# Staging of the ten key, value and query weight tiles at the start of the cross-attention stage

A Trainium2 kernel in raw Bass, reviewed for correctness before it was run.

## The reference

~~~python
import numpy as np
import jax
import jax.numpy as jnp
def _softmax(x, axis=-1):
    return jax.nn.softmax(x, axis=axis)
def _gelu(x):
    return jax.nn.gelu(x, approximate=True)
def _silu(x):
    return jax.nn.silu(x)
def _sigmoid(x):
    return jax.nn.sigmoid(x)
def _layernorm(x, axis=-1, eps=1e-05):
    m = jnp.mean(x, axis=axis, keepdims=True)
    v = jnp.var(x, axis=axis, keepdims=True)
    return (x - m) / jnp.sqrt(v + eps)
def _scatter_add(tgt, idx, src, axis=0):
    return tgt.at[idx].add(src)
def _segment_sum(src, seg, n):
    return jax.ops.segment_sum(src, seg, n)
kernel_name = 'mk_decoder_preln_d1_seqx_r2_96012c'
def setup_inputs(seed: int=0):
    np.random.seed(seed)
    _w = jnp.asarray
    def _rec_inputs():
        import jax
        import jax.numpy as jnp
        _rk = jax.random.key(seed)
        x = -0.0003929 + 0.9999 * jax.random.normal(jax.random.fold_in(_rk, 1), (8, 512, 512), jnp.float32)
        _lenS = 512 - jax.random.randint(jax.random.fold_in(_rk, 7), (8,), 0, max(1, 512 // 4) + 1, jnp.int32)
        _lenS2 = 512 - jax.random.randint(jax.random.fold_in(_rk, 8), (8,), 0, max(1, 512 // 4) + 1, jnp.int32)
        _ctx_768P = jax.random.normal(jax.random.fold_in(_rk, 11), (8, 16, 384), jnp.float32)
        _ctx_768c = jax.random.dirichlet(jax.random.fold_in(_rk, 511), 0.3 * jnp.ones((16,), jnp.float32), (8, 512))
        _ctx_768t = jnp.einsum('bsk,bkd->bsd', _ctx_768c, _ctx_768P)
        _ctx_768t = _ctx_768t * jax.lax.rsqrt(jnp.mean(jnp.square(_ctx_768t)) + 1e-12) * 0.953939
        ctx_768 = 0.00095986 + 0.999812 * (_ctx_768t + 0.3 * jax.random.normal(jax.random.fold_in(_rk, 611), (8, 512, 384), jnp.float32))
        _validS = jnp.arange(512)[None, :] < _lenS[:, None]
        _validS2 = jnp.arange(512)[None, :] < _lenS2[:, None]
        _causal = jnp.tril(jnp.ones((512, 512), dtype=bool))
        mask_BxS2_bf1 = jnp.ones((8, 512), dtype=bool)
        return (x, ctx_768, mask_BxS2_bf1)
    x, ctx_768, mask_BxS2_bf1 = _rec_inputs()
    def _L0_attn_setup():
        import jax, jax.numpy as jnp
        import numpy as np
        NUM_HEADS = 16
        HIDDEN = 512
        ATTN_DIM = 64
        HEAD_OUT = 64
        OUT_DIM = 512
        BATCH, SEQ = (2, 1024)
        def _split_heads(y, h):
            b, s, _ = y.shape
            return y.reshape(b, s, h, -1).transpose(0, 2, 1, 3)
        key = jax.random.key(seed)
        ks = jax.random.split(key, 9)
        s_in = 1.0 / np.sqrt(HIDDEN)
        s_o = 1.0 / np.sqrt(NUM_HEADS * HEAD_OUT)
        return {'x': jax.random.normal(ks[0], (BATCH, SEQ, HIDDEN), dtype=jnp.float32), 'Wq': jax.random.uniform(ks[1], (HIDDEN, NUM_HEADS * ATTN_DIM), jnp.float32, -s_in, s_in), 'bq': jax.random.uniform(ks[2], (NUM_HEADS * ATTN_DIM,), jnp.float32, -s_in, s_in), 'Wk': jax.random.uniform(ks[3], (HIDDEN, NUM_HEADS * ATTN_DIM), jnp.float32, -s_in, s_in), 'bk': jax.random.uniform(ks[4], (NUM_HEADS * ATTN_DIM,), jnp.float32, -s_in, s_in), 'Wv': jax.random.uniform(ks[5], (HIDDEN, NUM_HEADS * HEAD_OUT), jnp.float32, -s_in, s_in), 'bv': jax.random.uniform(ks[6], (HIDDEN, NUM_HEADS * HEAD_OUT)[1:], jnp.float32, -s_in, s_in), 'Wo': jax.random.uniform(ks[7], (NUM_HEADS * HEAD_OUT, OUT_DIM), jnp.float32, -s_o, s_o), 'bo': jax.random.uniform(ks[8], (OUT_DIM,), jnp.float32, -s_o, s_o)}
    _L0_attn_all = _L0_attn_setup()
    _L0_attn_in = {k: v for k, v in _L0_attn_all.items() if k in ('Wq', 'bq', 'Wk', 'bk', 'Wv', 'bv', 'Wo', 'bo')}
    del _L0_attn_all
    def _L0_xattn_setup():
        import jax, jax.numpy as jnp
        import numpy as np
        DIM = 512
        CTX_DIM = 384
        HEADS = 16
        key = jax.random.key(seed)
        ks = jax.random.split(key, 7)
        B, N, M = (4, 2048, 128)
        x = jax.random.normal(ks[0], (B, N, DIM), dtype=jnp.float32)
        context = jax.random.normal(ks[1], (B, M, CTX_DIM), dtype=jnp.float32)
        context_mask = jnp.ones((B, M), dtype=bool)
        s_d = 1.0 / np.sqrt(DIM)
        s_c = 1.0 / np.sqrt(CTX_DIM)
        Wq = jax.random.normal(ks[2], (DIM, DIM), dtype=jnp.float32) * s_d
        Wk = jax.random.normal(ks[3], (CTX_DIM, DIM), dtype=jnp.float32) * s_c
        Wv = jax.random.normal(ks[4], (CTX_DIM, DIM), dtype=jnp.float32) * s_c
        Wo = jax.random.normal(ks[5], (DIM, DIM), dtype=jnp.float32) * s_d
        return {'x': x, 'context': context, 'context_mask': context_mask, 'Wq': Wq, 'Wk': Wk, 'Wv': Wv, 'Wo': Wo}
    _L0_xattn_all = _L0_xattn_setup()
    _L0_xattn_in = {k: v for k, v in _L0_xattn_all.items() if k in ('Wq', 'Wk', 'Wv', 'Wo')}
    del _L0_xattn_all
    def _L0_ffn_setup():
        import jax, jax.numpy as jnp
        import numpy as np
        BLOCK = 32
        W_BITS = 4
        ACT_BITS = 16
        def act_qdq(x):
            qmax = 2.0 ** (ACT_BITS - 1) - 1.0
            scale = jnp.maximum(jnp.max(jnp.abs(x)) / qmax, 1e-12)
            return jnp.clip(jnp.round(x / scale), -qmax - 1.0, qmax) * scale
        def fixed_qdq_u16(x):
            scale = 1.0 / 65536.0
            return jnp.clip(jnp.round(x / scale), 0.0, 65535.0) * scale
        def lpbq_dequant(w):
            O, I = w.shape
            qmax = 2.0 ** (W_BITS - 1) - 1.0
            wb = w.reshape(O, I // BLOCK, BLOCK)
            s = jnp.maximum(jnp.max(jnp.abs(wb), axis=-1, keepdims=True) / qmax, 1e-12)
            wq = jnp.clip(jnp.round(wb / s), -qmax - 1.0, qmax) * s
            return wq.reshape(O, I)
        key = jax.random.key(seed)
        k1, k2, k3, k4 = jax.random.split(key, 4)
        B, S, H, I = (2, 2048, 512, 1536)
        x = jax.random.normal(k1, (B, S, H), jnp.float32)
        w_gate = jax.random.normal(k2, (I, H), jnp.float32) * 0.02
        w_up = jax.random.normal(k3, (I, H), jnp.float32) * 0.02
        w_down = jax.random.normal(k4, (H, I), jnp.float32) * 0.02
        return {'x': x, 'w_gate': w_gate, 'w_up': w_up, 'w_down': w_down}
    _L0_ffn_all = _L0_ffn_setup()
    _L0_ffn_in = {k: v for k, v in _L0_ffn_all.items() if k in ('w_gate', 'w_up', 'w_down')}
    del _L0_ffn_all
    return {'x': x, 'ctx_768': ctx_768, 'mask_BxS2_bf1': mask_BxS2_bf1, 'L0_attn_Wq': _L0_attn_in['Wq'], 'L0_attn_bq': _L0_attn_in['bq'], 'L0_attn_Wk': _L0_attn_in['Wk'], 'L0_attn_bk': _L0_attn_in['bk'], 'L0_attn_Wv': _L0_attn_in['Wv'], 'L0_attn_bv': _L0_attn_in['bv'], 'L0_attn_Wo': _L0_attn_in['Wo'], 'L0_attn_bo': _L0_attn_in['bo'], 'L0_xattn_Wq': _L0_xattn_in['Wq'], 'L0_xattn_Wk': _L0_xattn_in['Wk'], 'L0_xattn_Wv': _L0_xattn_in['Wv'], 'L0_xattn_Wo': _L0_xattn_in['Wo'], 'L0_ffn_w_gate': _L0_ffn_in['w_gate'], 'L0_ffn_w_up': _L0_ffn_in['w_up'], 'L0_ffn_w_down': _L0_ffn_in['w_down']}
def reference(x, ctx_768, mask_BxS2_bf1, L0_attn_Wq, L0_attn_bq, L0_attn_Wk, L0_attn_bk, L0_attn_Wv, L0_attn_bv, L0_attn_Wo, L0_attn_bo, L0_xattn_Wq, L0_xattn_Wk, L0_xattn_Wv, L0_xattn_Wo, L0_ffn_w_gate, L0_ffn_w_up, L0_ffn_w_down):
    import jax
    import jax.numpy as jnp
    def _L0_attn_ref(x, Wq, bq, Wk, bk, Wv, bv, Wo, bo):
        import jax, jax.numpy as jnp
        import numpy as np
        NUM_HEADS = 16
        HIDDEN = 512
        ATTN_DIM = 64
        HEAD_OUT = 64
        OUT_DIM = 512
        BATCH, SEQ = (2, 1024)
        def _split_heads(y, h):
            b, s, _ = y.shape
            return y.reshape(b, s, h, -1).transpose(0, 2, 1, 3)
        h = NUM_HEADS
        q = _split_heads(x @ Wq + bq, h)
        k = _split_heads(x @ Wk + bk, h)
        v = _split_heads(x @ Wv + bv, h)
        scale = 1.0 / jnp.sqrt(jnp.float32(ATTN_DIM))
        pattern = jnp.einsum('bhid,bhjd->bhij', k, q) * scale
        prob = jax.nn.softmax(pattern, axis=-2)
        out = jnp.einsum('bhis,bhid->bhsd', prob, v)
        b, _, s, dv = out.shape
        concat = out.transpose(0, 2, 1, 3).reshape(b, s, h * dv)
        return concat @ Wo + bo
    def _L0_xattn_ref(x, context, context_mask, Wq, Wk, Wv, Wo):
        import jax, jax.numpy as jnp
        import numpy as np
        DIM = 512
        CTX_DIM = 384
        HEADS = 16
        B, N, _ = x.shape
        M = context.shape[1]
        hd = DIM // HEADS
        scale = hd ** (-0.5)
        q = (x @ Wq).reshape(B, N, HEADS, hd).transpose(0, 2, 1, 3)
        k = (context @ Wk).reshape(B, M, HEADS, hd).transpose(0, 2, 1, 3)
        v = (context @ Wv).reshape(B, M, HEADS, hd).transpose(0, 2, 1, 3)
        scores = jnp.einsum('bhid,bhjd->bhij', q, k) * scale
        max_neg = -jnp.finfo(scores.dtype).max
        scores = jnp.where(context_mask[:, None, None, :], scores, max_neg)
        attn = jax.nn.softmax(scores, axis=-1)
        out = jnp.einsum('bhij,bhjd->bhid', attn, v)
        out = out.transpose(0, 2, 1, 3).reshape(B, N, DIM)
        return out @ Wo
    def _L0_ffn_ref(x, w_gate, w_up, w_down):
        import jax, jax.numpy as jnp
        import numpy as np
        BLOCK = 32
        W_BITS = 4
        ACT_BITS = 16
        def act_qdq(x):
            qmax = 2.0 ** (ACT_BITS - 1) - 1.0
            scale = jnp.maximum(jnp.max(jnp.abs(x)) / qmax, 1e-12)
            return jnp.clip(jnp.round(x / scale), -qmax - 1.0, qmax) * scale
        def fixed_qdq_u16(x):
            scale = 1.0 / 65536.0
            return jnp.clip(jnp.round(x / scale), 0.0, 65535.0) * scale
        def lpbq_dequant(w):
            O, I = w.shape
            qmax = 2.0 ** (W_BITS - 1) - 1.0
            wb = w.reshape(O, I // BLOCK, BLOCK)
            s = jnp.maximum(jnp.max(jnp.abs(wb), axis=-1, keepdims=True) / qmax, 1e-12)
            wq = jnp.clip(jnp.round(wb / s), -qmax - 1.0, qmax) * s
            return wq.reshape(O, I)
        x = act_qdq(x)
        up = act_qdq(x @ lpbq_dequant(w_up).T)
        gate = act_qdq(x @ lpbq_dequant(w_gate).T)
        sig = fixed_qdq_u16(jax.nn.sigmoid(gate))
        gate = act_qdq(gate * sig)
        o = act_qdq(gate * up)
        return o @ lpbq_dequant(w_down).T
    x = x + _L0_attn_ref(_layernorm(x, axis=-1), L0_attn_Wq, L0_attn_bq, L0_attn_Wk, L0_attn_bk, L0_attn_Wv, L0_attn_bv, L0_attn_Wo, L0_attn_bo)
    x = x + _L0_xattn_ref(_layernorm(x, axis=-1), ctx_768, mask_BxS2_bf1, L0_xattn_Wq, L0_xattn_Wk, L0_xattn_Wv, L0_xattn_Wo)
    x = x + _L0_ffn_ref(_layernorm(x, axis=-1), L0_ffn_w_gate, L0_ffn_w_up, L0_ffn_w_down)
    return x
_drawn_inputs = setup_inputs
def setup_inputs(seed=0):
    import zlib
    import numpy as np
    out = dict(_drawn_inputs(seed))
    spreads = {}
    factors = {'L0_attn_Wq': 8.0,
     'L0_attn_bq': 8.0,
     'L0_attn_Wk': 8.0,
     'L0_attn_bk': 64.0,
     'L0_attn_Wv': 3.863,
     'L0_attn_bv': 3.966,
     'L0_attn_Wo': 2.849,
     'L0_attn_bo': 11.436}
    for name, (base, spread) in spreads.items():
        noise = np.random.default_rng([zlib.crc32(name.encode()), seed]).standard_normal(out[name].shape)
        drawn = base * np.exp(spread * noise) if base else spread * noise
        out[name] = jnp.asarray(drawn.astype(out[name].dtype))
    for name, factor in factors.items():
        out[name] = (out[name] * factor).astype(out[name].dtype)
    return out
~~~

## The kernel before

This version passed the check below.

Parts that the change does not touch are left out, as marked.

~~~python
from contextlib import ExitStack
import concourse.bass as bass
from concourse import mybir
F32 = mybir.dt.float32
F32R = mybir.dt.float32r
I16 = mybir.dt.int16
U16 = mybir.dt.uint16
U8 = mybir.dt.uint8
ALU = mybir.AluOpType
ACT = mybir.ActivationFunctionType
AX_X = mybir.AxisListType.X
AX_XY = mybir.AxisListType.XY
RMAX = bass.bass_isa.ReduceOp.max
P = 128
B, S, D, CD = 8, 512, 512, 384
T = B * S
DK = D // P
CK = CD // P
NT = S // P
NH = 16
HB = B // 2
HD = 64
HP = NH // 2
XD = D // NH
XG = D // P
FF = 1536
FT = FF // P
CTX_TILES = D // P
BLK = 32
EPS = 1e-5
QMAX = 32767.0
WQMAX = 7.0
ONES = 3
BIG = float(2.0 ** 100)
class Space:
# ... lines 36 to 38 left out
    def sb(self, name, shape, dt=F32):
        return self.ctx.enter_context(self.nc.sbuf_tensor(f"{self.tag}_{name}", shape, dt))
    def ps(self, name, shape, dt=F32):
        return self.ctx.enter_context(self.nc.psum_tensor(f"{self.tag}_{name}", shape, dt))
    def sem(self, name):
        self.sems.append(self.nc.alloc_semaphore(f"{self.tag}_{name}"))
# ... lines 45 to 50 left out
class Dequant:
    STEPS = 6
# ... lines 53 to 100 left out
def self_attention_stage(nc, env):
# ... lines 102 to 104 left out
    KM, QM, VM = 0, 1, 2
    SCALE = HD ** -0.5
    N = B * HP
    LAST = N - HP
    DONE = LAST // HP * NT
    U = 8
    own = (slice(0, HD), slice(HD, P))
    other = (slice(HD, P), slice(0, HD))
    TR, AV, ER = 5, 6, 3
    EMPTY = (2, 6)
    PLAN = {True: {KM: (3, 3, 3, 3), QM: (0, 0, 0, 0, 6, 6), VM: (0, 0, 0, 0, 0, 0, 6, 6)},
            False: {KM: (5, 5, 2), QM: (0, 0, 3, 5, 4), VM: (0, 0, 0, 0, 0, 6, 6)}}
    with ExitStack() as ctx:
# ... lines 118 to 240 left out
        flat = lambda tile: tile.rearrange("p k t -> p (k t)")
        tail_raw = [flat(w_raw[:, m]) for m in range(3)] + [wo_raw[:, :], xr[:, 0], xr[:, 1], on[:, 0], on[:, 1]]
        tail_low = [(xh if p < DK else xl)[:, 0, p % DK] for p in range(HP)]
        tail_high = [flat(w[:, p // 6, p % 6 // 2, p % 2]) for p in range(HP)]
# ... lines 245 to 249 left out
        tail_xol = [xol[:, 0], xol[:, 1], ol[:, 0:DK], ol[:, DK:2 * DK]]
        block = ctx.enter_context(nc.Block())
        rows = lambda j: slice(j * P, (j + 1) * P)
        def out_weights(s, t):
# ... lines 254 to 268 left out
        def _(e):
            def load_raw(n):
                if n:
                    e.wait_ge(dve_w, 3 * n)
                for m in range(3):
                    e.dma_start(w_raw[:, m], weights[m][n]).then_inc(w_in, 16)
            def load_out_weights(k):
                if k:
                    e.wait_ge(dve_wo, k)
                e.dma_start(wo_raw[:, :], env["Wo"][k * P:(k + 1) * P, :]).then_inc(wo_in, 16)
            def store_split(n):
                e.wait_ge(act_w, 3 * n + 3)
                e.wait_ge(dve_w, 3 * n + 3)
                e.dma_start(wsp[n], f32(w[:, n % 2])).then_inc(w_out[n % 2], 16)
            def load_split(n):
# ... lines 284 to 377 left out
        def _(e):
            def split_weights(n, m):
                e.wait_ge(w_in, 48 * n + 48)
                if n >= 2:
                    e.wait_ge(pe_v, n - 1)
                    e.wait_ge(w_out[n % 2], 16 * (n // 2))
                nc.scalar.activation(w[:, n % 2, m, 0], w_raw[:, m], ACT.Copy,
                                     scale=SCALE if m == QM else 1.0).then_inc(act_w, 1)
            def split_out_weights(k):
                e.wait_ge(wo_in, 16 * k + 16)
# ... lines 388 to 412 left out
            def exponent(u):
                e.wait_ge(dve_mx, u + 1)
                if u >= U:
                    e.wait_ge(pe_tr, NT * ((u - U) // NT) + NT)
                nc.scalar.activation(ex[:, u % U], st[:, u % 2], ACT.Exp, bias=nm[:, u % U:u % U + 1],
                                     accum_out=sums[:, u % U:u % U + 1]).then_inc(act_ex, 1)
            def high_exponent(v):
# ... lines 420 to 498 left out
        def _(e):
            def split_weights(n, m):
                e.wait_ge(act_w, 3 * n + m + 1)
                if m == QM:
                    nc.vector.scalar_tensor_tensor(w[:, n % 2, m, 1], w_raw[:, m], SCALE, f32(w[:, n % 2, m, 0]),
                                                   ALU.mult, ALU.subtract).then_inc(dve_w, 1)
                else:
                    nc.vector.tensor_tensor(w[:, n % 2, m, 1], w_raw[:, m], f32(w[:, n % 2, m, 0]),
                                            ALU.subtract).then_inc(dve_w, 1)
            def split_out_weights(k):
                e.wait_ge(act_wo, k + 1)
# ... lines 510 to 683 left out
        def _(e):
# ... lines 685 to 690 left out
            def divide(u):
                e.wait_ge(dve_rs, u + 1)
                nc.gpsimd.tensor_scalar(ex[:, u % U], ex[:, u % U], rs[:, u % U:u % U + 1], 1.0,
                                        ALU.mult, ALU.mult).then_inc(pool_n, 1)
            def low_heads(j):
# ... lines 696 to 735 left out
        def _(e):
# ... lines 737 to 765 left out
            def start_projection(n, m):
                if m == KM:
                    if n < HP:
                        e.wait_ge(act_w, 3 * n + KM + 1)
                        e.wait_ge(dve_w, 3 * n + KM + 1)
                    else:
                        e.wait_ge(w_back[n % 2], 16 * ((n - HP) // 2) + 16)
# ... lines 773 to 777 left out
                elif m == QM:
                    if n < HP:
                        e.wait_ge(act_w, 3 * n + QM + 1)
                        e.wait_ge(dve_w, 3 * n + QM + 1)
                    if n:
                        e.wait_ge(act_va, n)
                        e.wait_ge(dve_vb, n)
                else:
                    if n < HP:
                        e.wait_ge(act_w, 3 * n + VM + 1)
                        e.wait_ge(dve_w, 3 * n + VM + 1)
                    e.wait_ge(act_k, 2 * n + 2)
                    e.wait_ge(dve_k, 2 * n + 2)
# ... lines 791 to 811 left out
            def turn(v):
# ... lines 813 to 817 left out
                for qt in range(NT):
                    last = nc.tensor.transpose(tr[:, v % 2, rows(qt)], ex[:, (first + qt) % U, rows(kt)], ident[:, :])
                last.then_inc(pe_tr, 1)
            def product(v):
# ... lines 822 to 870 left out
            for G, s, t in slots():
# ... lines 872 to 875 left out
                if s + 1 < N:
                    plan = PLAN[out_tile(s, 0) is not None]
                    for m, done in ((KM, pe_k), (QM, pe_q), (VM, pe_v)):
                        count = plan[m][t] if t < len(plan[m]) else 0
                        if count and not any(plan[m][:t]):
                            work[m] = start_projection(s + 1, m)
                        for _ in range(count):
                            last = next(work[m])
                        if count and t == len(plan[m]) - 1:
                            last.then_inc(done, 1)
                if t < 4 and out_tile(s, 0) is not None:
# ... lines 887 to 916 left out
def mask_stage(nc, env):
    with ExitStack() as ctx:
        sp = Space(nc, ctx, "mk")
        mask_u8 = sp.sb("mask_u8", [B, S], U8)
# ... lines 921 to 924 left out
        mask_out = sp.sem("mask_out")
        block = ctx.enter_context(nc.Block())
        @block.sync
        def _(e):
# ... lines 929 to 939 left out
def cross_attention_and_feed_forward_stage(nc, env):
    ident, ident_r, mhalf = env["ident"], env["ident_r"], env["minus_half"]
    c_raw, c_sums = env["c_raw"], env["c_sums"]
    SCALE = XD ** -0.5
    HS = 4
    U = HS * NT
    N = B * XG
    LM, LA, AV = 2, 8, 4
    EX, EL, RING = 5, 4, 3
    VW = 2 * XD + 2
    SW = NH * S // P
    OT = CTX_TILES
    TILES = B * NT
    RAW, SUM, XR = 3, 3, 6
    WO_AT = (1, 2, 6, 7)
    FIRST, LAST = -9, TILES + 3
    OUT_AT, OUT_PITCH = U * (N - 2) - 6, 4
    OUT_AFTER = FIRST - (OUT_AT - U * N - LA - AV) // OUT_PITCH
    MR = 3 * XD
    STACKS = 16 * 7
    KPASS, QPASS = (3, 3, 3), (0, 0, 0, 3, 3, 3, 3)
    VPASS = ((0, 0, 0, 0, 0, 0, 0, 3, 2, 2, 2), (0, 0, 0, 0, 0, 0, 0, 0, 0, 0, 0, 0, 3, 2, 2, 2))
    ORDER = (0, 1, 2, 6, 7, 8, 9, 3, 4, 5)
    HIGH = ("act", "pool", "act", "dve", "act", "pool", "act", "act")
    LOW = ("pool", "dve", "pool", "dve", "pool", "dve", "pool", "dve")
    xsc, gsc, usc, ssc = env["x_scale"], env["gate_scale"], env["up_scale"], env["silu_scale"]
    u_weights = [env[f"w_{name}"].rearrange("(j p) h -> j p h", p=P) for name in ("gate", "up")]
    HALF = HB * S
    W2 = 2 * S
    PIECES = T // W2
    BANKS = 4
    ROUNDS = 2 * FT
    AHEAD = 3
    EVEN, SPARE = 16, 128
    osc = env["prod_scale"]
    DRING, DR = 8, 4
    TOTAL = FT * PIECES
    LOADED = TOTAL - PIECES
    HT = D // P
    EACH = TOTAL // HT
    QUADS = FT // 4
    FCHUNKS = FT * B
    w_down = env["w_down"].rearrange("(j p) i -> j p i", p=P)
    x2_rows = env["x2"].rearrange("(g n p) d -> g p n d", n=NT, p=P)
    y_rows = env["out"].rearrange("(g n p) d -> g p n d", n=NT, p=P)
    def nth(table, engine, a):
        return sum(1 for i in range(a + 1) if table[i % len(table)] == engine)
    with ExitStack() as ctx:
        sp, su, sd = (Space(nc, ctx, name) for name in ("ca", "gu", "md"))
        with ExitStack() as life:
            hold = lambda name, shape, dt=F32: life.enter_context(nc.sbuf_tensor(f"ca_{name}", shape, dt))
            ex = hold("ex", [P, EX, S])
            eh = hold("eh", [P, EL, S], F32R)
            el = hold("el", [P, EL, S], F32R)
            negm = hold("negm", [P, 2, NT, HS], F32R)
            mrow = hold("mrow", [HS, S], F32R)
            osb = hold("osb", [VW, HS, S])
            sums = hold("sums", [P, SW])
            rec = hold("rec", [P, SW])
            rec_hi = hold("rec_hi", [P, SW], F32R)
            rec_lo = hold("rec_lo", [P, SW], F32R)
            vc1 = hold("vc1", [P, NT, NH, VW], F32R)
            hold("even", [P, EVEN])
            with ExitStack() as early:
                old = lambda name, shape, dt=F32: early.enter_context(nc.sbuf_tensor(f"ca_{name}", shape, dt))
                q4 = old("q4", [P, RING, HS, S], F32R)
                k4 = old("k4", [P, RING, HS, S], F32R)
                vc0 = old("vc0", [P, NT, NH, VW], F32R)
                w_hi = old("w_hi", [P, 10, D], F32R)
                w_lo = old("w_lo", [P, 10, D], F32R)
                cr = old("cr", [P, NT, CD])
                xq = old("xq", [P, 2, DK, S], F32R)
                xc = old("xc", [P, 2, CK, S], F32R)
                maskb = old("maskb", [P, S])
                qh = old("qh", [P, S], F32R)
                ql = old("ql", [P, S], F32R)
                km = old("km", [P, S])
                kh = old("kh", [P, S], F32R)
                kl = old("kl", [P, S], F32R)
            vc = (vc0, vc1)
            with ExitStack() as later:
                new = lambda name, shape, dt=F32: later.enter_context(nc.sbuf_tensor(f"ca_{name}", shape, dt))
# ... lines 1022 to 1039 left out
            bank = lambda name, shape: life.enter_context(nc.psum_tensor(f"ca_{name}", shape, F32))
# ... lines 1041 to 1046 left out
        with ExitStack() as life:
            gate = lambda name, shape, dt=F32: life.enter_context(nc.sbuf_tensor(f"gu_{name}", shape, dt))
            gate_bank = lambda name, shape: life.enter_context(nc.psum_tensor(f"gu_{name}", shape, F32))
            u_w_raw = gate("w_raw", [P, 2, D])
            wd = gate("wd", [P, 2, D])
            u_w_hi = gate("w_hi", [P, 2, DK, P], F32R)
            u_w_lo = gate("w_lo", [P, 2, DK, P], F32R)
            deq = Dequant(nc, gate, D, dve_q)
            qi = gate("qi", [P, 2, DK, S], I16)
# ... lines 1056 to 1072 left out
        with ExitStack() as life:
            down = lambda name, shape, dt=F32: life.enter_context(nc.sbuf_tensor(f"md_{name}", shape, dt))
# ... lines 1075 to 1086 left out
            db = down("b", [P, DRING, W2])
            d_w_hi = down("w_hi", [P, FT, D], F32R)
            d_w_lo = down("w_lo", [P, FT, D], F32R)
            with ExitStack() as first_half:
                half = lambda name, shape, dt=F32: first_half.enter_context(nc.sbuf_tensor(f"md_{name}", shape, dt))
                d_w_raw = half("w_raw", [P, FF])
                d_deq = Dequant(nc, half, FF, d_dve_q)
                half("below_g", [P, 112])
# ... lines 1095 to 1099 left out
            d_acc = life.enter_context(nc.psum_tensor("md_acc", [P, 2, NT, D], F32))
        c2, c3 = c23[:, 0, 0:1], c23[:, 1, 0:1]
        u_w_in = [su.sem(f"w_in{i}") for i in range(2)]
        u_pe_tr = su.sem("pe_tr")
        act_wh = su.sem("act_wh")
        dve_wl = su.sem("dve_wl")
        u_pe_acc = su.sem("pe_acc")
        act_ev = su.sem("act_ev")
        u_dve_mx = su.sem("dve_mx")
        u_out = [su.sem(f"out{i}") for i in range(2)]
        g_in = [su.sem(f"g_in{i}") for i in range(PIECES)]
        c_done = su.sem("c_done")
        act_gq = su.sem("act_gq")
        act_sg = su.sem("act_sg")
        dve_silu = su.sem("dve_silu")
        g_out = [su.sem(f"g_out{i}") for i in range(PIECES)]
        x_scale, g_scale = ScaleSteps(nc, su, xsc), ScaleSteps(nc, su, gsc)
        ab_in = [sd.sem(f"ab_in{i}") for i in range(DRING)]
        act_q = sd.sem("act_q")
        dve_pm = sd.sem("dve_pm")
        d_w_in = sd.sem("w_in")
        d_pe_tr = sd.sem("pe_tr")
        d_act_wh = sd.sem("act_wh")
        d_dve_wl = sd.sem("dve_wl")
        act_dq = sd.sem("act_dq")
        dve_oq = sd.sem("dve_oq")
        act_oh2 = sd.sem("act_oh")
        dve_ol2 = sd.sem("dve_ol")
        pe_ck = sd.sem("pe_ck")
        xb_in = [sd.sem(f"xb_in{i}") for i in range(2)]
        dve_y = sd.sem("dve_y")
        y_out = [sd.sem(f"y_out{i}") for i in range(2)]
        s_scale, u_scale, o_scale = (ScaleSteps(nc, sd, sc) for sc in (ssc, usc, osc))
        w_in = [sp.sem(f"w_in{i}") for i in range(EX)]
        act_w = sp.sem("act_w")
        dve_w = sp.sem("dve_w")
        ones_set = sp.sem("ones_set")
        cr_in = [sp.sem(f"cr_in{i}") for i in range(NT)]
        xq_in = [sp.sem(f"xq_in{i}") for i in range(2)]
        maskb_in = sp.sem("maskb_in")
        pe_ct = sp.sem("pe_ct")
        act_ch = sp.sem("act_ch")
        dve_cl = sp.sem("dve_cl")
        pe_k = sp.sem("pe_k")
        pe_q = sp.sem("pe_q")
        pe_v = sp.sem("pe_v")
        dve_km = sp.sem("dve_km")
        act_kh = sp.sem("act_kh")
        pool_kl = sp.sem("pool_kl")
        act_qh = sp.sem("act_qh")
        dve_ql = sp.sem("dve_ql")
        act_vh = sp.sem("act_vh")
        dve_vl = sp.sem("dve_vl")
        stacked = [sp.sem(f"stacked{r}") for r in range(RING)]
        pe_mx = sp.sem("pe_mx")
        dve_mx = sp.sem("dve_mx")
        pe_mr = sp.sem("pe_mr")
        act_mr = sp.sem("act_mr")
        mr_in = [sp.sem(f"mr_in{r}") for r in range(RING)]
        pe_st = sp.sem("pe_st")
        act_ex = sp.sem("act_ex")
        high_done = {x: sp.sem(f"{x}_eh") for x in ("act", "dve", "pool")}
# ... lines 1162 to 1187 left out
        dve_am = sp.sem("dve_am")
        block = ctx.enter_context(nc.Block())
        cols = lambda i: slice(i * P, (i + 1) * P)
        xs = env["ctx"].rearrange("(n p) d -> n p d", p=P)
        def columns(tile, n):
            if CK <= n < 2 * CK:
                return tile
            return tile.rearrange("p (g j d) -> p g d j", j=HS, d=XD)
        def split_columns(tile, n):
            if CK <= n < 2 * CK:
                return tile
# ... lines 1199 to 1214 left out
        xs_out = env["x2"].rearrange("(j p) d -> j p d", p=P)
        wo = env["Wo2"].rearrange("(k p) n -> k p n", p=P)
        CHUNKS = OT * B
        is_chunk = lambda n: 0 <= n < CHUNKS
        is_tile = lambda j: 0 <= j < TILES
        acc = lambda j: pj[:, 1] if j % 2 else mx[:, 0]
        pt = lambda j: ms if j % 2 else mx[:, 1]
        rows_at = lambda tile, g: tile[:, g * S:(g + 1) * S].rearrange("h (c w) -> h c w", w=SW)
        def out_slot(G):
            i = FIRST + (G - OUT_AT) // OUT_PITCH
            return i if G >= OUT_AT and (G - OUT_AT) % OUT_PITCH == 0 and i < OUT_AFTER else None
        def batch_sums(s, t, at):
            return s // XG - 1 if t == at and s % XG == 1 and 0 < s // XG else None
        turned = d_acc[:, 1]
        tokens = lambda b: (slice(None), slice(None), slice(b * S, (b + 1) * S))
        def piece(m):
            return (m // PIECES - 1) % FT, m % PIECES
        def down_columns(j, q):
            return (slice(None), slice(4 * q, 4 * q + 4), slice(j * P, (j + 1) * P))
        def gate_at(j, n):
            return env["gate"][j, :, n * W2:(n + 1) * W2]
        @block.sync
        def _(e):
            tiles = [(env[n].rearrange("(k p) n -> k p n", p=P), k)
                     for n, kk in (("Wk2", CK), ("Wv2", CK), ("Wq2", DK)) for k in range(kk)]
            def load_weights(i):
                w, k = tiles[ORDER[i]]
                if i >= EX:
                    e.wait_ge(dve_w, i - EX + 1)
                e.dma_start(ex[:, i % EX], w[k]).then_inc(w_in[i % EX], 16)
            def load_context(j):
                if j >= NT:
                    e.wait_ge(pe_ct, j - NT + 1)
                e.dma_start(cr[:, j % NT], xs[j]).then_inc(cr_in[j % NT], 16)
            def load_x(b, part):
                if b:
                    e.wait_ge(pe_q, XG * b)
                e.dma_start(f32(xq[:, part]), env["xn2_lo" if part else "xn2_hi"][:, :, b * S:(b + 1) * S]
                            ).then_inc(xq_in[part], 16)
            def load_mask(b):
                if b:
                    e.wait_ge(dve_km, XG * b)
                e.dma_start(maskb[:, :], env["mask_f"][b:b + 1, :].partition_broadcast(P)).then_inc(maskb_in, 16)
            def stack(n, tile, src, part):
                e.dma_start(f32(tile[part * XD:(part + 1) * XD, n % RING]), f32(src[:, :])
                            ).then_inc(stacked[n % RING], 16)
            def stack_keys(n):
                r = n % RING
                if n >= RING:
                    e.wait_ge(pe_st, U * (n - RING) + U)
                e.dma_start(f32(k4[MR:MR + 1, r]), env["mask_n"][n // XG:n // XG + 1, :].partition_broadcast(HS)).then_inc(stacked[r], 16)
                e.wait_ge(act_kh, n + 1)
                stack(n, k4, kh, 0)
                stack(n, k4, kh, 1)
                e.wait_ge(pool_kl, n + 1)
                stack(n, k4, kl, 2)
            def stack_queries(n):
# ... lines 1272 to 1298 left out
            def load_out_weights(k):
# ... lines 1300 to 1303 left out
                if k >= 2:
                    e.wait_ge(dve_w, len(ORDER) + k - 1)
                e.dma_start(wo_raw[:, k % 2], wo[k]).then_inc(wo_in[k % 2], 16)
            def load_chunk(n):
# ... lines 1308 to 1446 left out
            for u in range(XR):
                e.wait_ge(x2_out[u], 16 * len(range(u, TILES, XR)))
            for r in range(ROUNDS):
                j = r - FT
# ... lines 1451 to 1482 left out
        def _(e):
# ... lines 1484 to 1505 left out
            def exponent(a):
                e.wait_ge(pe_st, a + 1)
                if a >= EX:
                    wait_low(e, a - EX)
                elif a == 0:
                    e.wait_ge(dve_w, len(ORDER))
                nc.scalar.activation(ex[:, a % EX], st[:, a % 2], ACT.Exp, scale=SCALE).then_inc(act_ex, 1)
            def high_exponent(a):
                if HIGH[a % 8] != "act":
                    return
                e.wait_ge(act_ex, a + 1)
                if a >= EL:
                    e.wait_ge(pe_av, a - EL + 1)
                nc.scalar.activation(eh[:, a % EL], ex[:, a % EX], ACT.Copy).then_inc(high_done["act"], 1)
            def out_rows(n, j):
                e.wait_ge(pe_av, U * n + NT * j + NT)
# ... lines 1522 to 1555 left out
            def out_work(i):
                if i in (24, 30):
                    u_high_weights((i - 24) // 6)
                if i - FIRST in WO_AT:
                    k = WO_AT.index(i - FIRST)
                    e.wait_ge(wo_in[k % 2], 16 * (k // 2) + 16)
                    nc.scalar.activation(wo_hi[:, k], wo_raw[:, k % 2], ACT.Copy).then_inc(act_w, 1)
                if i == OUT_AFTER + 5:
                    high_reciprocals(B - 1)
                n, j = i + 4, i - 2
                if is_tile(j):
                    e.wait_ge(pool_rs, 2 * j + 2)
                    if j >= 2:
                        e.wait_ge(pe_tr, j - 1)
                        e.wait_ge(dve_am, j - 1)
                    nc.scalar.activation(xn[:, j % 2], x2[:, j % XR], ACT.Identity, scale=rstd[:, j % 4:j % 4 + 1],
                                         bias=shift[:, j % 4:j % 4 + 1]).then_inc(act_xn, 1)
                if is_chunk(n):
                    g = n // OT
                    e.wait_ge(dve_o, n + 1)
                    if g >= 2:
                        e.wait_ge(pe_acc, NT * (g - 1))
                    nc.scalar.activation(oh[:, g % 2, n % OT], osum[:, n % SUM], ACT.Copy).then_inc(act_oh, 1)
                if is_tile(j - 1):
                    j -= 1
                    e.wait_ge(pe_tr, j + 1)
                    if j == 0:
                        e.wait_ge(pe_st, U * N)
                    nc.scalar.activation(xn3[:, :, cols(j)], pt(j).rearrange("p (k t) -> p k t", t=P),
                                         ACT.Copy).then_inc(act_xo, 1)
            for i, n in enumerate(ORDER):
                if i < NT:
                    high_context(i)
                e.wait_ge(w_in[i % EX], 16 * (i // EX) + 16)
                nc.scalar.activation(split_columns(w_hi[:, n], n), columns(ex[:, i % EX], n), ACT.Copy).then_inc(act_w, 1)
            for G, s, t in slots():
                n = s + 2
                j = emptied(t)
                if j is not None:
                    m = s if t == LA + NT + AV else s - 1
                    if 0 <= m < N:
                        out_rows(m, j)
                if t == 4 and 0 <= s < N:
                    max_row(s)
                if t == 11 and value_tile(s, 0) is not None:
                    high_value(value_tile(s, 0))
                if t == 0 and value_tile(s - 1, 1) is not None:
                    high_value(value_tile(s - 1, 1))
                if t % 2 == 0 and context_tile(s, t - 1) is not None:
                    high_context(context_tile(s, t - 1))
                a = G - LA
                if 0 <= a - 1 < U * N:
                    high_exponent(a - 1)
                if 0 <= a < U * N:
                    exponent(a)
                if t == 4 and n < N:
                    high_key(n)
                if t == 7 and n < N:
                    high_query(n)
                if batch_sums(s, t, 6) is not None:
                    high_reciprocals(batch_sums(s, t, 6))
                if out_slot(G) is not None:
# ... lines 1618 to 1689 left out
        def _(e):
# ... lines 1691 to 1716 left out
            def high_exponent(a):
# ... lines 1718 to 1720 left out
                if a >= EL:
                    e.wait_ge(pe_av, a - EL + 1)
                nc.vector.tensor_copy(eh[:, a % EL], ex[:, a % EX]).then_inc(high_done["dve"], 1)
            def low_exponent(a):
                if LOW[a % 8] != "dve":
                    return
                wait_high(e, a)
                nc.vector.tensor_tensor(el[:, a % EL], ex[:, a % EX], f32(eh[:, a % EL]),
                                        ALU.subtract).then_inc(low_done["dve"], 1)
            def reciprocals(b):
# ... lines 1731 to 1737 left out
            def u_weights_tile(r):
# ... lines 1739 to 1741 left out
                deq.tile(e, u_w_raw[:, r % 2], wd[:, r % 2], r % 2, deq.STEPS * r)
# ... lines 1743 to 1770 left out
            def out_work(i):
# ... lines 1772 to 1778 left out
                if i - FIRST - 1 in WO_AT:
                    k = WO_AT.index(i - FIRST - 1)
                    e.wait_ge(act_w, len(ORDER) + k + 1)
                    nc.vector.tensor_tensor(wo_lo[:, k], wo_raw[:, k % 2], f32(wo_hi[:, k]),
                                            ALU.subtract).then_inc(dve_w, 1)
                if i == OUT_AFTER + 4:
                    reciprocals(B - 1)
# ... lines 1786 to 1796 left out
                    nc.vector.tensor_tensor(x2[:, j % XR], acc(j), x2[:, j % XR], ALU.add).then_inc(dve_x2, 1)
                n = i + 3
                if is_chunk(n):
                    e.wait_ge(act_oh, n + 1)
                    nc.vector.tensor_tensor(ol[:, n // OT % 2, n % OT], osum[:, n % SUM],
                                            f32(oh[:, n // OT % 2, n % OT]), ALU.subtract).then_inc(dve_ol, 1)
                if is_tile(j):
                    e.wait_ge(dve_x2, j + 1)
                    nc.vector.bn_stats(stats[:, j % 2], x2[:, j % XR]).then_inc(dve_st, 1)
                if is_tile(j):
                    e.wait_ge(dve_st, 3 * j + 1)
                    nc.vector.bn_aggr(mv[:, j % 4], stats[:, j % 2]).then_inc(dve_st, 1)
                if is_tile(j - 1):
                    m = j - 1
                    e.wait_ge(act_xn, m + 1)
                    nc.vector.tensor_reduce(env["xn3_max"][:, m:m + 1], xn[:, m % 2], AX_X, ALU.max,
                                            apply_absolute_value=True).then_inc(dve_am, 1)
                if is_tile(j):
                    e.wait_ge(dve_st, 3 * j + 2)
                    nc.vector.tensor_scalar(ve[:, j % 4:j % 4 + 1], mv[:, j % 4, 1:2], EPS, None,
                                            ALU.add).then_inc(dve_st, 1)
            nc.vector.memset(f32(vc0[:, :, :, 2 * XD:VW]), 1.0).then_inc(ones_set, 1)
            nc.vector.memset(f32(vc1[:, :, :, 2 * XD:VW]), 1.0).then_inc(ones_set, 1)
            for i, n in enumerate(ORDER):
                if i < NT:
                    low_context(i)
                e.wait_ge(act_w, i + 1)
                nc.vector.tensor_tensor(split_columns(w_lo[:, n], n), columns(ex[:, i % EX], n),
                                        f32(split_columns(w_hi[:, n], n)), ALU.subtract).then_inc(dve_w, 1)
            for G, s, t in slots():
                n = s + 2
                m = G + U - LM - 1
                if 0 <= m < U * N and m % 2 == 0:
                    maxima(m)
                if t == 11 and value_tile(s, 0) is not None:
                    low_value(value_tile(s, 0))
                if t == 0 and value_tile(s - 1, 1) is not None:
                    low_value(value_tile(s - 1, 1))
                if t % 2 == 0 and context_tile(s, t - 1) is not None:
                    low_context(context_tile(s, t - 1))
                a = G - LA
                if 0 <= a - 1 < U * N:
                    high_exponent(a - 1)
                if 0 <= a - 2 < U * N:
                    low_exponent(a - 2)
                if t == 3 and n < N:
                    masked_key(n)
                if t == 8 and n < N:
                    low_query(n)
                if batch_sums(s, t, 5) is not None:
                    reciprocals(batch_sums(s, t, 5))
                if batch_sums(s, t, 8) is not None:
                    low_reciprocals(batch_sums(s, t, 8))
                if out_slot(G) is not None:
                    out_work(out_slot(G))
# ... lines 1852 to 1947 left out
        def _(e):
# ... lines 1949 to 1953 left out
            def high_exponent(a):
# ... lines 1955 to 1957 left out
                if a >= EL:
                    e.wait_ge(pe_av, a - EL + 1)
                nc.gpsimd.tensor_scalar(eh[:, a % EL], ex[:, a % EX], 1.0, 1.0, ALU.mult,
                                        ALU.mult).then_inc(high_done["pool"], 1)
            def low_exponent(a):
                if LOW[a % 8] != "pool":
                    return
                wait_high(e, a)
                nc.gpsimd.tensor_tensor(el[:, a % EL], ex[:, a % EX], f32(eh[:, a % EL]),
                                        ALU.subtract).then_inc(low_done["pool"], 1)
            def selector():
# ... lines 1969 to 2022 left out
        def _(e):
# ... lines 2024 to 2041 left out
            def key_projection(n):
# ... lines 2043 to 2045 left out
                if n == 0:
                    e.wait_ge(dve_w, CK)
                if n:
                    e.wait_ge(dve_km, n)
                for i, (w, part) in enumerate(((w_hi, 0), (w_lo, 0), (w_hi, 1))):
                    for k in range(CK):
                        yield nc.tensor.matmul(pj[:, 0], w[:, k, cols(n % XG)], xc[:, part, k],
                                               start=(i == 0 and k == 0), stop=(i == 2 and k == CK - 1))
            def query_projection(n):
                b, g = n // XG, n % XG
                if n == 0:
                    e.wait_ge(dve_w, CK + DK)
                if n:
                    e.wait_ge(dve_ql, n)
                for i, (w, part) in enumerate(((w_hi, 0), (w_lo, 0), (w_hi, 1))):
                    if g == 0 and i != 1:
                        e.wait_ge(xq_in[part], 16 * b + 16)
# ... lines 2063 to 2065 left out
            def value_projection(j):
                bank_free()
                if j == 0:
                    e.wait_ge(dve_w, len(ORDER))
                kt = j % NT
                for i, (part, w) in enumerate(((0, w_hi), (0, w_lo), (1, w_hi))):
                    for k in range(CK):
                        yield nc.tensor.matmul(ms[:, :], xc[:, part, k, cols(kt)], w[:, CK + k],
# ... lines 2074 to 2110 left out
            def out_product(i):
                g, c = i // NT, i % NT
                if i == 0:
                    e.wait_ge(dve_w, len(ORDER) + OT)
                    e.wait_ge(dve_mx, U * N)
                if i >= 2:
# ... lines 2117 to 2173 left out
            for G, s, t in slots():
# ... lines 2175 to 2182 left out
                if n < N:
# ... lines 2184 to 2187 left out
                    for name, plan, done in (("k", KPASS, pe_k), ("q", QPASS, pe_q)):
                        for _ in range(plan[t] if t < len(plan) else 0):
                            last = next(work[name])
                        if t == len(plan) - 1:
                            last.then_inc(done, 1)
                for i, plan in enumerate(VPASS):
                    if value_tile(s, i) is None or t >= len(plan) or not plan[t]:
                        continue
                    if not any(plan[:t]):
                        work["v"] = value_projection(value_tile(s, i))
                    for _ in range(plan[t]):
                        last = next(work["v"])
                    if t == len(plan) - 1:
                        last.then_inc(pe_v, 1)
                        issued["value"] += 1
# ... lines 2203 to 2245 left out
class Scale:
    def __init__(self, sp, name, columns):
        self.partial = sp.sb(f"{name}_max", [P, columns])
        self.name = name
        self.columns = columns
        self.row = sp.sb(f"{name}_row", [P, 1])
        self.all = sp.sb(f"{name}_all", [P, 1])
        self.scale = sp.sb(f"{name}_scale", [P, 1])
        self.inverse = sp.sb(f"{name}_inv", [P, 1])
def setup_stage(nc, env, ctx):
# ... lines 2256 to 2258 left out
    env["minus_half"] = mhalf = sp.sb("minus_half", [P, 8])
    for name, columns in (("x", T // P), ("gate", 2 * FT), ("up", 2 * FT), ("silu", 4 * FT), ("prod", 4 * FT)):
        env[f"{name}_scale"] = Scale(sp, name, columns)
    env["xn3_max"] = env["x_scale"].partial
    made = sp.sem("made")
    with nc.Block() as block:
        @block.gpsimd
        def _(e):
# ... lines 2267 to 2275 left out
_INS = ["x", "ctx_768", "mask_BxS2_bf1", "L0_attn_Wq", "L0_attn_bq", "L0_attn_Wk", "L0_attn_bk", "L0_attn_Wv",
        "L0_attn_bv", "L0_attn_Wo", "L0_attn_bo", "L0_xattn_Wq", "L0_xattn_Wk", "L0_xattn_Wv", "L0_xattn_Wo",
        "L0_ffn_w_gate", "L0_ffn_w_up", "L0_ffn_w_down"]
_ENV = ["x", "ctx", "mask", "Wq", "bq", "Wk", "bk", "Wv", "bv", "Wo", "bo", "Wq2", "Wk2", "Wv2", "Wo2",
        "w_gate", "w_up", "w_down"]
def decoder_layer(nc, args, out):
# ... lines 2282 to 2285 left out
    for name, shape in (("o_raw", [HP, P, T]), ("w_split", [HP, P, 3, 2, DK, P]),
# ... lines 2287 to 2291 left out
        env[name] = nc.dram_tensor(name, shape, F32, kind="Internal").ap()
    with ExitStack() as ctx:
        setup_stage(nc, env, ctx)
        mask_stage(nc, env)
        self_attention_stage(nc, env)
        cross_attention_and_feed_forward_stage(nc, env)
def kernel(**inputs):
    import numpy as _np
    import concourse.bacc as _bacc
    from concourse import mybir as _mybir
    from concourse.bass_utils import run_bass_kernel_spmd as _run
    nc = _bacc.Bacc("TRN2", target_bir_lowering=False, num_devices=1)
    arrays, args = {}, []
    for name in _INS:
# ... lines 2306 to 2309 left out
        args.append(nc.dram_tensor(f"in_{name}_dram", a.shape, _mybir.dt.from_np(a.dtype), kind="ExternalInput").ap())
    out = nc.dram_tensor("out_0_dram", (B, S, D), _mybir.dt.from_np(_np.dtype("float32")), kind="ExternalOutput").ap()
# ... lines 2312 to 2315 left out
~~~

## The change

The ten raw weight tiles of cross attention used to pass through the five-slot `ex` ring, so the second five loads waited for the vector engine to finish splitting the first five. The change gives the last five tiles their own staging tensor `w_raw`, laid over memory that `eh` and `el` use only later, so that it costs no SBUF. All ten loads can then be issued at once, and the high and low splits read from the list `raw`.

~~~diff
--- before.py
+++ after.py
@@ -988,8 +988,10 @@
         sp, su, sd = (Space(nc, ctx, name) for name in ("ca", "gu", "md"))
         with ExitStack() as life:
             hold = lambda name, shape, dt=F32: life.enter_context(nc.sbuf_tensor(f"ca_{name}", shape, dt))
             ex = hold("ex", [P, EX, S])
+            with ExitStack() as staged:
+                w_raw = staged.enter_context(nc.sbuf_tensor("ca_w_raw", [P, len(ORDER) - EX, S], F32))
             eh = hold("eh", [P, EL, S], F32R)
             el = hold("el", [P, EL, S], F32R)
             negm = hold("negm", [P, 2, NT, HS], F32R)
             mrow = hold("mrow", [HS, S], F32R)
@@ -1130,8 +1132,9 @@
         dve_y = sd.sem("dve_y")
         y_out = [sd.sem(f"y_out{i}") for i in range(2)]
         s_scale, u_scale, o_scale = (ScaleSteps(nc, sd, sc) for sc in (ssc, usc, osc))
         w_in = [sp.sem(f"w_in{i}") for i in range(EX)]
+        raw = [ex[:, i] for i in range(EX)] + [w_raw[:, i] for i in range(len(ORDER) - EX)]
         act_w = sp.sem("act_w")
         dve_w = sp.sem("dve_w")
         ones_set = sp.sem("ones_set")
         cr_in = [sp.sem(f"cr_in{i}") for i in range(NT)]
@@ -1238,11 +1241,9 @@
             tiles = [(env[n].rearrange("(k p) n -> k p n", p=P), k)
                      for n, kk in (("Wk2", CK), ("Wv2", CK), ("Wq2", DK)) for k in range(kk)]
             def load_weights(i):
                 w, k = tiles[ORDER[i]]
-                if i >= EX:
-                    e.wait_ge(dve_w, i - EX + 1)
-                e.dma_start(ex[:, i % EX], w[k]).then_inc(w_in[i % EX], 16)
+                e.dma_start(raw[i], w[k]).then_inc(w_in[i % EX], 16)
             def load_context(j):
                 if j >= NT:
                     e.wait_ge(pe_ct, j - NT + 1)
                 e.dma_start(cr[:, j % NT], xs[j]).then_inc(cr_in[j % NT], 16)
@@ -1586,9 +1587,9 @@
             for i, n in enumerate(ORDER):
                 if i < NT:
                     high_context(i)
                 e.wait_ge(w_in[i % EX], 16 * (i // EX) + 16)
-                nc.scalar.activation(split_columns(w_hi[:, n], n), columns(ex[:, i % EX], n), ACT.Copy).then_inc(act_w, 1)
+                nc.scalar.activation(split_columns(w_hi[:, n], n), columns(raw[i], n), ACT.Copy).then_inc(act_w, 1)
             for G, s, t in slots():
                 n = s + 2
                 j = emptied(t)
                 if j is not None:
@@ -1820,9 +1821,9 @@
             for i, n in enumerate(ORDER):
                 if i < NT:
                     low_context(i)
                 e.wait_ge(act_w, i + 1)
-                nc.vector.tensor_tensor(split_columns(w_lo[:, n], n), columns(ex[:, i % EX], n),
+                nc.vector.tensor_tensor(split_columns(w_lo[:, n], n), columns(raw[i], n),
                                         f32(split_columns(w_hi[:, n], n)), ALU.subtract).then_inc(dve_w, 1)
             for G, s, t in slots():
                 n = s + 2
                 m = G + U - LM - 1
~~~

## The check

The check is the build for the chip, then a run in the instruction-level simulator with its race detector on. The run must end, and the outputs must be finite and agree with the reference within bounds. The ways it can end:

A. it passes
B. a data race: two accesses to the same memory (SBUF, PSUM or DRAM) that nothing orders, a PSUM bank conflict among them
C. a semaphore race: a wait that different increments can meet, or an increment or clear that is not ordered with a wait and can change what the wait sees
D. deadlock or hang: instructions wait on each other for ever, whether the build finds the cycle, the simulator stops, or the run times out
E. NaN or inf turns up in an output or on the way
F. wrong values: finite, but they differ from the reference by more than the check allows
G. a read of memory that was never written or still holds another tile's data, or an access out of bounds
H. the build refuses the kernel: no space, an operand or instruction that the hardware rules do not allow, or a check of the builder such as low-precision accumulation
I. the chip stops the program with an error

## The review, before the run

**Space and shapes.** `w_raw` is [128, 5, 512] fp32, 10 KiB per partition. It is freed at once, and `eh` and `el` (8 KiB each) are allocated next, so it covers all of `eh` and slot 0 of `el`. The peak does not grow. Using a tensor after its stack closes is already the idiom here (`early`, `later`). `raw` has 5 + 5 entries for the ten indices of `ORDER`, and each tile is [128, 512]. Safe.

**`ex` slots against exponents.** ACT's `exponent(0)` still does `e.wait_ge(dve_w, len(ORDER))`. Each `dve_w` increment follows `act_w >= i + 1`, so both readers of every raw tile are done by then. Safe.

**`w_raw` against `eh` and `el`.** ACT's `high_exponent(a)` waits `act_ex >= a + 1`. The DVE and Pool versions need the same exponent, though that line is not shown for them. The first `act_ex` increment comes after `dve_w >= 10`. Every `low_exponent` goes through `wait_high`. The overlay is therefore ordered transitively behind the last split.

**Overlay against the previous stage.** The loads now write the `eh`/`el` addresses at the stage's start. `ex`, `cr` and `xq` already rely on the previous block having ended, and nothing shown makes this region different.

**Splits and consumers.** The order of `act_w` and `dve_w` increments is unchanged: ten each, then the output weights. PE's waits on `CK`, `CK + DK` and `len(ORDER)` keep their meaning. Values and dtypes are unchanged.

**`w_in`, the least trusted place.** There are still only five semaphores: `w_in = [sp.sem(f"w_in{i}") for i in range(EX)]`. Load i increments `w_in[i % EX]`, so loads 0 and 5 share `w_in[0]`, 1 and 6 share `w_in[1]`, and so on up to 4 and 9.

Before, load 5 waited `dve_w >= 1`. That required ACT's split 0, which in turn required `w_in[0] >= 16`. The first wait had therefore been met before the second DMA could add anything.

The change deletes that wait because the destinations no longer collide, but the wait also separated the two rounds of increments. Now nothing in `load_weights` keeps DMA 5 from being in flight with DMA 0.

ACT at i = 0 waits `16 * (0 // 5) + 16 = 16` on a semaphore that can reach 32 from two unordered transfers. Eight increments from each would satisfy it with half of `raw[0]` still missing. The second round's wait of 32 needs both transfers and is sound. The first-round waits, i = 0 to 4, are all ambiguous.

Being issued from the same queue does not help. The Trainium skill's page "DMA: Bandwidth & Descriptors" says completion is not FIFO per issuing engine. It describes this same case of two in-flight DMAs sharing a semaphore, and asks for one semaphore per in-flight slot.

The calling lines of the sync prologue are not shown. Even an intervening `load_context(4)`, which waits `pe_ct >= 1`, would not prove that ACT had passed its wait on `w_in[0]`.

The rest of the kernel avoids the pattern. Self attention waits for the full `48 * n + 48` before using any of its three tiles, and `cr_in`, `xq_in` and `x2_out` are per slot. A detector should report the wait on `w_in` as one that different increments can meet. It might instead report the unordered read of `raw[0]`. Ten semaphores with a wait of 16 on each would remove the ambiguity, if the kernel has five more to spare.

**Other risks.** The new name `raw` could shadow a tile in unshown lines, which would break the build. No deadlock is possible from removing a wait on the producer side.

Chances: A 6%, B 7%, C 80%, D 1%, E 1%, F 1%, G 1%, H 3%, I 0%.

Forecast: C

## The result

The version failed with a semaphore race.

~~~text
SemaphoreRace: SP (I-23490) increments semaphore 167:ca_w_in0 from 16 to 32 and is not ordered after Activation (I-25752)'s wait for it >= 16, which can be met by SP (I-23480) (incremented it to 16) and also by this update: on hardware the wait may pass after either.
~~~

## The repair

A later version passed the same check. Against the failing version:

~~~diff
--- before.py
+++ after.py
@@ -1236,19 +1236,19 @@
             return (slice(None), slice(4 * q, 4 * q + 4), slice(j * P, (j + 1) * P))
         def gate_at(j, n):
             return env["gate"][j, :, n * W2:(n + 1) * W2]
         @block.sync
         def _(e):
             tiles = [(env[n].rearrange("(k p) n -> k p n", p=P), k)
                      for n, kk in (("Wk2", CK), ("Wv2", CK), ("Wq2", DK)) for k in range(kk)]
             def load_weights(i):
                 w, k = tiles[ORDER[i]]
-                e.dma_start(raw[i], w[k]).then_inc(w_in[i % EX], 16)
+                e.dma_start(raw[i], w[k]).then_inc(w_in[i // 2], 16)
             def load_context(j):
                 if j >= NT:
                     e.wait_ge(pe_ct, j - NT + 1)
                 e.dma_start(cr[:, j % NT], xs[j]).then_inc(cr_in[j % NT], 16)
             def load_x(b, part):
                 if b:
                     e.wait_ge(pe_q, XG * b)
                 e.dma_start(f32(xq[:, part]), env["xn2_lo" if part else "xn2_hi"][:, :, b * S:(b + 1) * S]
                             ).then_inc(xq_in[part], 16)
@@ -1581,19 +1581,19 @@
                     j -= 1
                     e.wait_ge(pe_tr, j + 1)
                     if j == 0:
                         e.wait_ge(pe_st, U * N)
                     nc.scalar.activation(xn3[:, :, cols(j)], pt(j).rearrange("p (k t) -> p k t", t=P),
                                          ACT.Copy).then_inc(act_xo, 1)
             for i, n in enumerate(ORDER):
                 if i < NT:
                     high_context(i)
-                e.wait_ge(w_in[i % EX], 16 * (i // EX) + 16)
+                e.wait_ge(w_in[i // 2], 32)
                 nc.scalar.activation(split_columns(w_hi[:, n], n), columns(raw[i], n), ACT.Copy).then_inc(act_w, 1)
             for G, s, t in slots():
                 n = s + 2
                 j = emptied(t)
                 if j is not None:
                     m = s if t == LA + NT + AV else s - 1
                     if 0 <= m < N:
                         out_rows(m, j)
                 if t == 4 and 0 <= s < N:
~~~

## Which parts matter

Each of these was run through the same check:

- only the part of the repair at lines 1245 to 1245 (from `e.dma_start(raw[i], w[k]).then_inc(w_in[i % EX], 16)`) of the failing version: failed with a semaphore race ("SemaphoreRace: Activation (I-25752) waits for semaphore $167 ca_w_in0 >= 16, which can be met by SP (I-23480) (incremented it to 16) and also by SP (I-23481) (incremented it to 32): on hardware the wait may pass after either.")
- only the part of the repair at lines 1590 to 1590 (from `e.wait_ge(w_in[i % EX], 16 * (i // EX) + 16)`) of the failing version: passed the check

## Why

**The fault.** The change removes `e.wait_ge(dve_w, i - EX + 1)` from `load_weights` but keeps `.then_inc(w_in[i % EX], 16)`. `EX` is 5, so loads 0 and 5 both raise `w_in[0]`, each by 16. ACT's first trip waits `16 * (0 // 5) + 16 = 16` on that semaphore.

In the version before, load 5 waited for `dve_w >= 1`. That increment follows `e.wait_ge(act_w, i + 1)` at i = 0, and the `act_w` increment follows ACT's own wait on `w_in[0]`. So the wait for 16 had passed before load 5 could add anything. The removed wait had two uses. It kept the `ex` slot from being overwritten, and it kept the two rounds of increments apart. The new `w_raw` tensor replaces only the first use.

After the change nothing places load 5 behind ACT's wait, and the tool says so. I-25752 is the wait for `>= 16`. Of ACT's two waits on `ca_w_in0`, at i = 0 for 16 and at i = 5 for 32, only the first has that value. I-23480 is the first increment, load 0. I-23490 takes the semaphore from 16 to 32, so it is load 5.

The waits at i = 1 to 4 have the same shape on `w_in[1]` to `w_in[4]`. The tool named only `ca_w_in0`.

**The repair.** Loads 2k and 2k + 1 now raise `w_in[k]`, and ACT waits for 32 on it at both trips. The semaphore's whole total is 2 × 16 = 32, so the wait needs both loads complete. No other increment can meet it, and both `raw` tiles have landed. Nothing in `load_weights` keeps the ten loads from being in flight together. Each pair's first split now also waits for the pair's second load.

**What the runs of parts decide.**

- The new increment line alone failed. Loads 0 and 1 then share `w_in[0]` while ACT still waits for 16. The tool names I-23480 and I-23481 as the two increments that can meet it.
- The new wait line alone passed. Under either mapping each semaphore ends at 32, so every wait becomes a wait for the full total and the ambiguity is gone. This line is what removes the reported message.

**Cure or silence.** The wait line alone leaves waits whose index does not match the load. With increments still on `w_in[i % EX]`, the trip at i = 1 waits on `w_in[0]`, which loads 0 and 5 raise, and then reads `raw[1]`, which load 1 fills and reports on `w_in[1]`. The trips at i = 2, 3 and 4 also read tiles whose own semaphore ACT has not yet waited on. From i = 5 on, the needed semaphore has been waited on by that trip or an earlier one.

The check accepted this anyway. One possible reason is that load 5 was issued later on the same queue, so that its full count also stands for loads 1 to 4. The runs do not settle this, nor whether some line left out orders those reads. The two lines together need no such assumption, because each wait covers the load that its split reads. So line 1590 decides the verdict, and line 1245 makes the wait match the data.

The `w_raw` allocation and the `raw` list are unchanged by the repair and passed with it.

## On a chip

Harm is likely possible on a chip: ACT could pass its wait for 16 on partial increments from loads 0 and 5 and split `raw[0]` before it has landed. This rests on the Trainium skill's page "DMA: Bandwidth & Descriptors", which says completion is not in order per issuing engine and reports stale reads on trn2 when two DMAs in flight shared one semaphore. No run above was made on a chip.

## The review in hindsight

The review forecast C and named the right semaphore, the right pair of loads and the right wait. The deciding step was to ask what else the deleted line had done: "but the wait also separated the two rounds of increments". It then put numbers on it, 16 awaited on a semaphore that can reach 32 from two transfers.

It also closed the overlay of `w_raw` on `eh` and `el` by following `act_ex` back to `dve_w >= 10`, and that layout stayed in the version that passed.

It allowed that the tool might report the read of `raw[0]` instead; the tool reported the semaphore. Its proposed repair, ten semaphores with a wait of 16 on each, was not run. The repair that passed keeps the five semaphores and pairs the loads. No real flaw shows in the argument for the forecast.

## What to carry to other kernels

When a change gives transfers separate buffers and drops the wait that guarded buffer reuse, check whether that wait also kept two increments of one semaphore apart. Check that each wait asks for the full total of all increments that can have been issued on its semaphore before the wait passes, or that those it does not count are ordered after the wait or after the ones it counts, or that each transfer in flight has its own semaphore. Also check that the semaphore waited on is the one raised by the transfer whose data is read: the run with only the wait line changed passed although its index no longer matched the loads.
